# Reordering of the attention-to-feed-forward hand-over on the vector and scalar engines, with an earlier first gate projection on the tensor engine

A Trainium2 kernel in raw Bass, reviewed for correctness before it was run.

## The reference

~~~python
import numpy as np
import jax
import jax.numpy as jnp
def _softmax(x, axis=-1):
    return jax.nn.softmax(x, axis=axis)
def _gelu(x):
    return jax.nn.gelu(x, approximate=True)
def _silu(x):
    return jax.nn.silu(x)
def _sigmoid(x):
    return jax.nn.sigmoid(x)
def _layernorm(x, axis=-1, eps=1e-05):
    m = jnp.mean(x, axis=axis, keepdims=True)
    v = jnp.var(x, axis=axis, keepdims=True)
    return (x - m) / jnp.sqrt(v + eps)
def _scatter_add(tgt, idx, src, axis=0):
    return tgt.at[idx].add(src)
def _segment_sum(src, seg, n):
    return jax.ops.segment_sum(src, seg, n)
kernel_name = 'mk_lm_tower_d1_tok_ids2048_r4_9703bc'
def setup_inputs(seed: int=0):
    np.random.seed(seed)
    _w = jnp.asarray
    def _rec_inputs():
        import jax
        import jax.numpy as jnp
        _rk = jax.random.key(seed)
        x = jax.random.randint(jax.random.fold_in(_rk, 1), (2, 1024), 0, 12564, jnp.int32)
        return x
    x = _rec_inputs()
    def _L0_tok_setup():
        import jax, jax.numpy as jnp
        import numpy as np
        VOCAB, DIM, RANK = (50257, 512, 16)
        ALPHA = 32.0
        SCALING = ALPHA / RANK
        key = jax.random.key(seed)
        k1, k2, k3, k4 = jax.random.split(key, 4)
        input_ids = jax.random.randint(k1, (4, 1024), 0, VOCAB, dtype=jnp.int64)
        W = jax.random.normal(k2, (VOCAB, DIM), dtype=jnp.float32) * 0.02
        lora_A = jax.random.normal(k3, (RANK, VOCAB), dtype=jnp.float32) * 0.02
        lora_B = jax.random.normal(k4, (DIM, RANK), dtype=jnp.float32)
        return {'input_ids': input_ids, 'W': W, 'lora_A': lora_A, 'lora_B': lora_B}
    _L0_tok_all = _L0_tok_setup()
    _L0_tok_in = {k: v for k, v in _L0_tok_all.items() if k in ('W', 'lora_A', 'lora_B')}
    del _L0_tok_all
    def _L0_attn_setup():
        import jax, jax.numpy as jnp
        import numpy as np
        B, N, H = (2, 1024, 512)
        NH, HD = (16, 128)
        BLK = 64
        EPS = 1e-06
        def _lightning_attn(x, slope_rate, w_qkv, w_gate, w_out, norm_w):
            b, n, _ = x.shape
            h, d = (NH, HD)
            nb = n // BLK
            qkv = jax.nn.silu(jnp.einsum('bnf,of->bno', x, w_qkv))
            qkv = qkv.reshape(b, n, h, 3 * d)
            q, k, v = jnp.split(qkv, 3, axis=-1)
            q = q.transpose(0, 2, 1, 3)
            k = k.transpose(0, 2, 1, 3)
            v = v.transpose(0, 2, 1, 3)
            s = slope_rate.astype(jnp.float32)
            arr = jnp.arange(1, BLK + 1, dtype=jnp.float32)
            q_decay = jnp.exp(-s * arr[:, None])
            k_decay = jnp.exp(-s * (BLK - arr)[:, None])
            idx = arr[:, None] - arr[None, :]
            diag_decay = jnp.where(idx >= 0, jnp.exp(-s * idx), 0.0)
            block_decay = jnp.exp(-s * BLK)
            qb = q.reshape(b, h, nb, BLK, d).transpose(2, 0, 1, 3, 4)
            kb = k.reshape(b, h, nb, BLK, d).transpose(2, 0, 1, 3, 4)
            vb = v.reshape(b, h, nb, BLK, d).transpose(2, 0, 1, 3, 4)
            def step(kv, blk):
                qi, ki, vi = blk
                o_inter = jnp.einsum('bhmd,bhde->bhme', qi * q_decay, kv)
                qk = jnp.einsum('bhmd,bhnd->bhmn', qi, ki) * diag_decay
                o_intra = jnp.einsum('bhmn,bhne->bhme', qk, vi)
                kv_new = block_decay * kv + jnp.einsum('bhmd,bhme->bhde', ki * k_decay, vi)
                return (kv_new, o_inter + o_intra)
            kv0 = jnp.zeros((b, h, d, d), dtype=jnp.float32)
            _, out = jax.lax.scan(step, kv0, (qb, kb, vb))
            out = out.transpose(1, 2, 0, 3, 4).reshape(b, h, n, d)
            out = out.transpose(0, 2, 1, 3).reshape(b, n, h * d)
            var = jnp.mean(out * out, axis=-1, keepdims=True)
            out = norm_w * (out * jax.lax.rsqrt(var + EPS))
            gate = jax.nn.sigmoid(jnp.einsum('bnf,of->bno', x, w_gate))
            return jnp.einsum('bno,fo->bnf', gate * out, w_out)
        key = jax.random.key(seed)
        ks = jax.random.split(key, 5)
        scale = 0.02
        x = jax.random.normal(ks[0], (B, N, H), dtype=jnp.float32)
        slopes = (1.0 / 2.0 ** (8.0 * np.arange(1, NH + 1) / NH)).astype(np.float32)
        slope_rate = jnp.asarray(slopes).reshape(NH, 1, 1)
        w_qkv = jax.random.normal(ks[1], (3 * NH * HD, H), dtype=jnp.float32) * scale
        w_gate = jax.random.normal(ks[2], (NH * HD, H), dtype=jnp.float32) * scale
        w_out = jax.random.normal(ks[3], (H, NH * HD), dtype=jnp.float32) * scale
        norm_w = jnp.ones((NH * HD,), dtype=jnp.float32)
        return {'hidden_states': x, 'slope_rate': slope_rate, 'w_qkv': w_qkv, 'w_gate': w_gate, 'w_out': w_out, 'norm_w': norm_w}
    _L0_attn_all = _L0_attn_setup()
    _L0_attn_in = {k: v for k, v in _L0_attn_all.items() if k in ('slope_rate', 'w_qkv', 'w_gate', 'w_out', 'norm_w')}
    del _L0_attn_all
    def _L0_ffn_setup():
        import jax, jax.numpy as jnp
        import numpy as np
        DIM_IN = 512
        DIM_HIDDEN = 2048
        key = jax.random.key(seed)
        k_x, k_g, k_u, k_d = jax.random.split(key, 4)
        s_in = 1.0 / np.sqrt(DIM_IN)
        s_hid = 1.0 / np.sqrt(DIM_HIDDEN)
        x = jax.random.normal(k_x, (4, 512, DIM_IN), dtype=jnp.float32)
        w_gate = jax.random.uniform(k_g, (DIM_HIDDEN, DIM_IN), jnp.float32, -s_in, s_in)
        w_up = jax.random.uniform(k_u, (DIM_HIDDEN, DIM_IN), jnp.float32, -s_in, s_in)
        w_down = jax.random.uniform(k_d, (DIM_IN, DIM_HIDDEN), jnp.float32, -s_hid, s_hid)
        return {'x': x, 'w_gate': w_gate, 'w_up': w_up, 'w_down': w_down}
    _L0_ffn_all = _L0_ffn_setup()
    _L0_ffn_in = {k: v for k, v in _L0_ffn_all.items() if k in ('w_gate', 'w_up', 'w_down')}
    del _L0_ffn_all
    return {'x': x, 'L0_tok_W': _L0_tok_in['W'], 'L0_tok_lora_A': _L0_tok_in['lora_A'], 'L0_tok_lora_B': _L0_tok_in['lora_B'], 'L0_attn_slope_rate': _L0_attn_in['slope_rate'], 'L0_attn_w_qkv': _L0_attn_in['w_qkv'], 'L0_attn_w_gate': _L0_attn_in['w_gate'], 'L0_attn_w_out': _L0_attn_in['w_out'], 'L0_attn_norm_w': _L0_attn_in['norm_w'], 'L0_ffn_w_gate': _L0_ffn_in['w_gate'], 'L0_ffn_w_up': _L0_ffn_in['w_up'], 'L0_ffn_w_down': _L0_ffn_in['w_down']}
def reference(x, L0_tok_W, L0_tok_lora_A, L0_tok_lora_B, L0_attn_slope_rate, L0_attn_w_qkv, L0_attn_w_gate, L0_attn_w_out, L0_attn_norm_w, L0_ffn_w_gate, L0_ffn_w_up, L0_ffn_w_down):
    import jax
    import jax.numpy as jnp
    def _L0_tok_ref(input_ids, W, lora_A, lora_B):
        import jax, jax.numpy as jnp
        import numpy as np
        VOCAB, DIM, RANK = (50257, 512, 16)
        ALPHA = 32.0
        SCALING = ALPHA / RANK
        base = jnp.take(W, input_ids, axis=0)
        a_tok = jnp.take(lora_A, input_ids, axis=1)
        delta = jnp.einsum('rbs,dr->bsd', a_tok, lora_B)
        return base + delta * SCALING
    def _L0_attn_ref(hidden_states, slope_rate, w_qkv, w_gate, w_out, norm_w):
        import jax, jax.numpy as jnp
        import numpy as np
        B, N, H = (2, 1024, 512)
        NH, HD = (16, 128)
        BLK = 64
        EPS = 1e-06
        def _lightning_attn(x, slope_rate, w_qkv, w_gate, w_out, norm_w):
            b, n, _ = x.shape
            h, d = (NH, HD)
            nb = n // BLK
            qkv = jax.nn.silu(jnp.einsum('bnf,of->bno', x, w_qkv))
            qkv = qkv.reshape(b, n, h, 3 * d)
            q, k, v = jnp.split(qkv, 3, axis=-1)
            q = q.transpose(0, 2, 1, 3)
            k = k.transpose(0, 2, 1, 3)
            v = v.transpose(0, 2, 1, 3)
            s = slope_rate.astype(jnp.float32)
            arr = jnp.arange(1, BLK + 1, dtype=jnp.float32)
            q_decay = jnp.exp(-s * arr[:, None])
            k_decay = jnp.exp(-s * (BLK - arr)[:, None])
            idx = arr[:, None] - arr[None, :]
            diag_decay = jnp.where(idx >= 0, jnp.exp(-s * idx), 0.0)
            block_decay = jnp.exp(-s * BLK)
            qb = q.reshape(b, h, nb, BLK, d).transpose(2, 0, 1, 3, 4)
            kb = k.reshape(b, h, nb, BLK, d).transpose(2, 0, 1, 3, 4)
            vb = v.reshape(b, h, nb, BLK, d).transpose(2, 0, 1, 3, 4)
            def step(kv, blk):
                qi, ki, vi = blk
                o_inter = jnp.einsum('bhmd,bhde->bhme', qi * q_decay, kv)
                qk = jnp.einsum('bhmd,bhnd->bhmn', qi, ki) * diag_decay
                o_intra = jnp.einsum('bhmn,bhne->bhme', qk, vi)
                kv_new = block_decay * kv + jnp.einsum('bhmd,bhme->bhde', ki * k_decay, vi)
                return (kv_new, o_inter + o_intra)
            kv0 = jnp.zeros((b, h, d, d), dtype=jnp.float32)
            _, out = jax.lax.scan(step, kv0, (qb, kb, vb))
            out = out.transpose(1, 2, 0, 3, 4).reshape(b, h, n, d)
            out = out.transpose(0, 2, 1, 3).reshape(b, n, h * d)
            var = jnp.mean(out * out, axis=-1, keepdims=True)
            out = norm_w * (out * jax.lax.rsqrt(var + EPS))
            gate = jax.nn.sigmoid(jnp.einsum('bnf,of->bno', x, w_gate))
            return jnp.einsum('bno,fo->bnf', gate * out, w_out)
        return _lightning_attn(hidden_states, slope_rate, w_qkv, w_gate, w_out, norm_w)
    def _L0_ffn_ref(x, w_gate, w_up, w_down):
        import jax, jax.numpy as jnp
        import numpy as np
        DIM_IN = 512
        DIM_HIDDEN = 2048
        gate = jnp.einsum('bsd,hd->bsh', x, w_gate)
        up = jnp.einsum('bsd,hd->bsh', x, w_up)
        gated = jax.nn.silu(gate) * up
        return jnp.einsum('bsh,dh->bsd', gated, w_down)
    h = _L0_tok_ref(x, L0_tok_W, L0_tok_lora_A, L0_tok_lora_B)
    h = h + _L0_attn_ref(_layernorm(h, axis=-1), L0_attn_slope_rate, L0_attn_w_qkv, L0_attn_w_gate, L0_attn_w_out, L0_attn_norm_w)
    h = h + _L0_ffn_ref(_layernorm(h, axis=-1), L0_ffn_w_gate, L0_ffn_w_up, L0_ffn_w_down)
    return h
_drawn_inputs = setup_inputs
def setup_inputs(seed=0):
    import zlib
    import numpy as np
    out = dict(_drawn_inputs(seed))
    spreads = {'L0_attn_norm_w': (1.0, 0.2)}
    factors = {}
    for name, (base, spread) in spreads.items():
        noise = np.random.default_rng([zlib.crc32(name.encode()), seed]).standard_normal(out[name].shape)
        drawn = base * np.exp(spread * noise) if base else spread * noise
        out[name] = jnp.asarray(drawn.astype(out[name].dtype))
    for name, factor in factors.items():
        out[name] = (out[name] * factor).astype(out[name].dtype)
    return out
~~~

## The kernel before

This version passed the check below.

Parts that the change does not touch are left out, as marked.

~~~python
from contextlib import ExitStack
import numpy as np
import concourse.bass as bass
from concourse import mybir
from concourse.alu_op_type import AluOpType as ALU
F32 = mybir.dt.float32
F32R = mybir.dt.float32r
I32 = mybir.dt.int32
ACT = mybir.ActivationFunctionType
P = 128
D = 512
KC = D // P
T = 2048
TILES = T // P
BLOCK = 512
BT = BLOCK // P
BLOCKS = T // BLOCK
SEQ_TILES = 1024 // P
HEADS = 16
INNER = HEADS * P
KINDS = "kqgo"
FFN_KINDS = "kgo"
GROUP = D // P
GROUPS = HEADS // GROUP
CHUNKS = 2048 // P
RANK = 16
PARTS = 96
SCALING = 32.0 / RANK
LN_EPS = 1e-5
RMS_EPS = 1e-6
STEPS = HEADS * BLOCKS
F_STEPS = CHUNKS * BLOCKS
PEELED = BLOCKS - 1
LAST_HEADS = 2
SCANS = SEQ_TILES - 1
SCALE_FIRST, SCALE_REST = (0, 1), (2, 3)
ROOT_OPS = 2 + 3 * 3
ROOT_MAGIC = 0x5F3759DF
LN_OPS = 2 * BT + ROOT_OPS + 2
RMS_OPS = ROOT_OPS
TAB = 2 * P + 1
DMA = 16
# ... lines 43 to 57 left out
def build(nc, ids, table, lora_a, lora_b, slopes, norm_w, attn_w, ffn_w, v_store, out):
    with ExitStack() as ctx:
        def sb(name, shape, dt=F32):
            return ctx.enter_context(nc.sbuf_tensor(name, shape, dt))
        def sem(name):
            return ctx.enter_context(nc.semaphore(name))
# ... lines 64 to 89 left out
        var, newton, rstd, shift = (sb(n, [P, BT]) for n in ("var", "newton", "rstd", "shift"))
        o_var, o_newton, o_r = (sb(n, [P, BT]) for n in ("o_var", "o_newton", "o_r"))
        aT = sb("aT", [PARTS, BLOCK], F32R)
        loraB = sb("loraB", [PARTS, D], F32R)
        b_raw = scores[0:PARTS, :]
        exponent_i = acc[:, TILES - 2, 0:TAB].bitcast(I32)
        A, B, TK, TV, ST, KV, O, Y3 = (
            ctx.enter_context(nc.psum_tensor(f"bank_{n}", [P, BLOCK], F32))
# ... lines 98 to 115 left out
        ss_summed, o_var_ready = sem("ss_summed"), sem("o_var_ready")
        rms_op = sem("rms_op")
        loaded = {n: sem(f"loaded_{n}") for n in KINDS}
        w_hi_done = {n: sem(f"w_hi_done_{n}") for n in KINDS}
        w_ready = {n: sem(f"w_ready_{n}") for n in KINDS}
        v_projected, v_silu = sem("v_projected"), sem("v_silu")
        v_w_used = sem("v_w_used")
        v_stored = [sem(f"v_stored{x}") for x in range(2)]
        v_loaded = [sem(f"v_loaded{x}") for x in range(2)]
        proj = {n: sem(f"proj_{n}") for n in "kqg"}
        sigmoid = {n: sem(f"sigmoid_{n}") for n in "kq"}
        silu = {n: sem(f"silu_{n}") for n in "kq"}
# ... lines 128 to 153 left out
        def late_work(kk):
            early = kk - (LAST_HEADS * BLOCKS - 2)
            return (BLOCKS + early if early >= 0 else None), (early + 1 if early >= -1 else None)
        def first_state(c):
            return 0 if c.second else 1
        def scans(c):
            return SCANS - BT if c.second else BT
        def f_banks(c):
            return (TK, TV) if c.tc % 2 else (A, B)
        turn_banks = (TV, TK, O, Y3)
        late_banks = (O, TK, TV, Y3)
        v_banks = (A, B, ST, KV)
        def f_turn_banks(n):
            return (O, Y3) + ((TK, TV) if n % 2 else (A, B))
        @block.sync
        def _(sp):
# ... lines 170 to 177 left out
            def load(n, src, count):
                wait_apart(sp, w_ready[n], count)
                sp.dma_start(raw[n], src.rearrange("a p n -> (a p) n")).then_inc(loaded[n], DMA)
            with sp.Fori(0, GROUPS) as g:
                for tc in range(BLOCKS):
                    wait_apart(sp, v_silu, TILES * g + BT * (tc + 1))
# ... lines 184 to 188 left out
            with sp.Fori(1, HEADS) as i:
                for x, n in enumerate(KINDS):
                    load(n, attn_w[bass.ds(GROUPS + i, 1), x], GROUPS + i)
            with sp.Fori(0, CHUNKS) as j:
                for x, n in enumerate(FFN_KINDS):
                    load(n, ffn_w[bass.ds(j, 1), x], GROUPS + HEADS + j)
            for t in range(TILES):
                sp.wait_ge(d_added, BT * F_STEPS - TILES + t + 1)
# ... lines 197 to 199 left out
        def _(pool):
# ... lines 201 to 219 left out
            def mask_table(c):
                wait_apart(pool, tab_exp, c.head + 1)
                nc.gpsimd.affine_select(out=decay_qk, in_=decay_qk, compare_op=ALU.is_ge, fill=0.0, base=0,
                                        pattern=[[1, P]], channel_multiplier=-1).then_inc(tab_ready, 1)
# ... lines 224 to 246 left out
            def split_low(n, count):
                pool.wait_ge(w_hi_done[n], count)
                nc.gpsimd.tensor_tensor(w_lo[n][:, :], raw[n][:, :], w_hi[n][:, :].bitcast(F32),
                                        ALU.subtract).then_inc(w_ready[n], 1)
            def slot(i, kk, rms=None):
                c = Step(i, kk)
                if c.tc == 0 and not c.first_ever:
# ... lines 254 to 256 left out
                if c.tc == BLOCKS - 1:
                    split_low("k", GROUPS + c.head + 2)
                pool.wait_ge(silu["q"], c.done)
                nc.gpsimd.tensor_tensor(four(q_dec), four(q), for_each_tile(decay_q), ALU.mult
                                        ).then_inc(q_dec_done, 1)
                if c.tc == BLOCKS - 1:
                    for n in "g" if c.last_head else "qg":
                        split_low(n, GROUPS + c.head + 2)
                if rms is not None:
                    add_scaled(rms)
                if c.tc == 0 and not c.first_ever:
                    split_low("o", GROUPS + c.head + 1)
            for b in range(BLOCKS):
                zero_acc(b)
# ... lines 271 to 278 left out
            add_squares(Step(HEADS - 1, BLOCKS - 1))
            split_low("o", GROUPS + HEADS + 1)
            add_scaled(BLOCKS - 1)
            with pool.Fori(1, CHUNKS) as j:
                for n in FFN_KINDS:
                    split_low(n, GROUPS + HEADS + j + 1)
        @block.scalar
        def _(act):
            def decay_table(c):
                act_waits = (("states", states, SCANS * c.seq), ("masked", masked, c.s), ("q_dec", q_dec_done, c.s))
                if not c.first_ever:
                    for _, used, count in act_waits:
                        wait_apart(act, used, count)
                nc.scalar.activation(tab[:, :], exponent[:, :], ACT.Exp, scale=column(slope, c.head)
                                     ).then_inc(tab_exp, 1)
            def split_high(n, count):
                act.wait_ge(loaded[n], DMA * count)
                nc.scalar.copy(w_hi[n][:, :], raw[n][:, :]).then_inc(w_hi_done[n], 1)
            def normalise(n):
                act.wait_ge(ln_op, LN_OPS * (n + 1))
                for c in range(BT):
                    t = BT * (n % BLOCKS) + c
                    nc.scalar.activation(acc[:, t, :], h[:, t, :], ACT.Identity, scale=rstd[:, c:c + 1],
                                         bias=shift[:, c:c + 1]).then_inc(xn_ready, 1)
            def scale_rest(b):
                act.wait_ge(rms_op, RMS_OPS * (b + 1))
                for c in SCALE_REST:
                    nc.scalar.activation(acc[:, BT * b + c, :], acc[:, BT * b + c, :], ACT.Copy, scale=o_r[:, c:c + 1]
                                         ).then_inc(acc_scaled, 1)
            def xn_high(n, banks):
# ... lines 309 to 353 left out
            def v_block(g, tc):
                first = isinstance(g, int)
                norm, delta = tc + 1, tc + 2
                if first and delta < BLOCKS:
                    lora_high(delta)
                v_tiles(g, tc, (0,))
                if first and delta < BLOCKS:
                    keep_lora_rows(delta)
                v_tiles(g, tc, (1,))
                if first and norm < BLOCKS:
                    normalise(norm)
                v_tiles(g, tc, (2,))
                if first and norm < BLOCKS:
                    xn_high(norm, turn_banks)
                if tc == BLOCKS - 1:
# ... lines 369 to 374 left out
            for tc in range(BLOCKS):
                v_block(0, tc)
            with act.Fori(1, GROUPS) as g:
                for tc in range(BLOCKS):
                    v_block(g, tc)
            def load_v(c):
                act.dma_start(v_toks[:, c.parity, :], v_store[bass.ds(c.head, 1), c.tc].rearrange("a p n -> (a p) n")
                              ).then_inc(v_loaded[c.parity], DMA)
            act.wait_ge(v_stored[0], DMA * GROUPS * BLOCKS // 2)
            act.wait_ge(v_stored[1], DMA)
            load_v(Step(0, 0))
            load_v(Step(0, 1))
            def slot(i, kk, ln=None, rms=None):
                c = Step(i, kk)
                last_ever = c.last_head and c.tc == BLOCKS - 1
                act.wait_ge(proj["k"], c.done)
                if not c.first_ever:
                    act.wait_ge(scored, c.s)
# ... lines 393 to 403 left out
                if c.tc == 0:
                    act.wait_ge(tab_exp, c.head + 1)
                nc.scalar.activation(k_tok[:, :], TK[:, :], ACT.Copy, scale=decay_k).then_inc(k_tok_done, 1)
                act.wait_ge(proj["q"], c.done)
                if not c.first_ever:
                    act.wait_ge(q_dec_done, c.s)
                nc.scalar.activation(q[:, :], A[:, :], ACT.Sigmoid).then_inc(sigmoid["q"], 1)
                if c.tc == BLOCKS - 1:
                    for n in "k" if c.last_head else "kq":
                        split_high(n, GROUPS + c.head + 2)
                if ln is not None:
                    normalise(ln)
                    xn_high(ln, late_banks)
                if rms is not None:
                    scale_rest(rms)
                if c.first_ever:
                    act.wait_ge(v_stored[1], DMA * GROUPS * BLOCKS // 2)
                act.wait_ge(proj["g"], c.done)
                nc.scalar.activation(gate[:, :], B[:, :], ACT.Sigmoid).then_inc(gate_done, 1)
                if c.tc == BLOCKS - 1:
                    split_high("g", GROUPS + c.head + 2)
                if c.tc == 0 and not c.first_ever:
                    act.wait_ge(y_done, BT * c.s)
                    split_high("o", GROUPS + c.head + 1)
            for kk in range(PEELED):
                slot(0, kk)
# ... lines 430 to 432 left out
            for kk in range(PEELED, LAST_HEADS * BLOCKS):
                slot(HEADS - LAST_HEADS, kk, *late_work(kk))
            end = Step(HEADS - 1, BLOCKS - 1)
            o_high(end)
            squares(end)
            def f_silu_of(c):
                act.wait_ge(fg_proj, c.done)
                if not c.first_ever:
                    act.wait_ge(f_mul, c.s)
                nc.scalar.activation(gate[:, :], f_banks(c)[0][:, :], ACT.Silu).then_inc(f_silu, 1)
            def f_high(c):
                act.wait_ge(f_mul, c.done)
                if c.first_ever:
                    act.wait_ge(y_done, BT * STEPS)
                else:
                    act.wait_ge(d_done, BT * c.s)
                nc.scalar.copy(o_hi[:, :], o[:, :]).then_inc(f_hi, 1)
            def f_slot(i, kk, norm=None, turned=None):
                c = Step(i, kk)
                f_silu_of(c)
                if c.first_ever:
                    act.wait_ge(y_done, BT * STEPS)
                    split_high("o", GROUPS + HEADS + 1)
                if norm is not None:
                    normalise(norm)
                if c.first_ever:
                    scale_rest(BLOCKS - 1)
                if turned is not None:
                    xn_high(turned, f_turn_banks(turned))
                if c.tc == BLOCKS - 1 and not c.last_head:
                    split_high("k", GROUPS + HEADS + c.head + 2)
                f_high(c)
                if c.tc == 0 and not c.first_ever:
                    split_high("o", GROUPS + HEADS + c.head + 1)
                if c.tc == BLOCKS - 1 and not c.last_head:
                    act.wait_ge(fu_proj, c.done)
                    split_high("g", GROUPS + HEADS + c.head + 2)
            f_slot(0, 0, norm=BLOCKS + 2)
            f_slot(0, 1, turned=BLOCKS + 2)
            f_slot(0, 2, norm=BLOCKS + 3, turned=BLOCKS + 3)
            with act.Fori(0, CHUNKS - 1) as i:
                for kk in range(PEELED, PEELED + BLOCKS):
                    f_slot(i, kk)
            f_slot(CHUNKS - 1, BLOCKS - 1)
        @block.vector
        def _(dve):
            def add_deltas(n, banks, tiles=range(BT)):
                for c in tiles:
                    t = BT * n + c
                    dve.wait_ge(delta_done, t + 1)
                    dve.wait_ge(gathered[t], DMA)
                    nc.vector.scalar_tensor_tensor(h[:, t, :], banks[c][:, :], SCALING, h[:, t, :],
                                                   ALU.mult, ALU.add).then_inc(h_ready, 1)
            def inverse_root(y, tmp, x, op, ops):
                bits = tmp[:, :].bitcast(I32)
                nc.vector.tensor_scalar(bits, x[:, :].bitcast(I32), 1, None, ALU.logical_shift_right).then_inc(op, 1)
                dve.wait_ge(op, ops + 1)
                nc.vector.tensor_scalar(y[:, :].bitcast(I32), bits, -1.0, float(ROOT_MAGIC), ALU.mult, ALU.add
                                        ).then_inc(op, 1)
                for n in range(ops + 2, ops + ROOT_OPS, 3):
                    dve.wait_ge(op, n)
                    nc.vector.tensor_tensor(tmp[:, :], y[:, :], y[:, :], ALU.mult).then_inc(op, 1)
                    dve.wait_ge(op, n + 1)
                    nc.vector.scalar_tensor_tensor(tmp[:, :], tmp[:, :], -0.5, x[:, :], ALU.mult, ALU.mult
                                                   ).then_inc(op, 1)
                    dve.wait_ge(op, n + 2)
                    nc.vector.scalar_tensor_tensor(y[:, :], tmp[:, :], 1.5, y[:, :], ALU.add, ALU.mult
                                                   ).then_inc(op, 1)
            def rms_factor(n):
                b, ops = n % BLOCKS, RMS_OPS * (n % BLOCKS)
                sums = TV[:, 0:2 * BT].rearrange("p (t a) -> p t a", a=2)[:, :, 0]
                dve.wait_ge(ss_summed, b + 1)
                nc.vector.tensor_scalar(o_var[:, :], sums, 1.0 / INNER, RMS_EPS, ALU.mult, ALU.add
                                        ).then_inc(o_var_ready, 1)
                dve.wait_ge(o_var_ready, b + 1)
                if b:
                    dve.wait_ge(acc_scaled, len(SCALE_REST) * b)
                inverse_root(o_r, o_newton, o_var, rms_op, ops)
            def scale_and_add(b):
                dve.wait_ge(rms_op, RMS_OPS * (b + 1))
                for c in SCALE_FIRST:
                    t = BT * b + c
                    nc.vector.scalar_tensor_tensor(h[:, t, :], acc[:, t, :], o_r[:, c:c + 1], h[:, t, :],
                                                   ALU.mult, ALU.add).then_inc(h_ready, 1)
            def statistics(n, tiles):
                for c in tiles:
                    if n < BLOCKS:
                        dve.wait_ge(h_ready, BT * n + c + 1)
                    elif c in SCALE_FIRST:
                        dve.wait_ge(h_ready, TILES + len(SCALE_FIRST) * (n - BLOCKS) + c + 1)
                    else:
                        dve.wait_ge(h_added, len(SCALE_REST) * (n - BLOCKS) + c - SCALE_REST[0] + 1)
                    if n and not c:
                        dve.wait_ge(ln_op, LN_OPS * n)
                    nc.vector.bn_stats(stats[:, c, :], h[:, BT * (n % BLOCKS) + c, :]).then_inc(ln_op, 1)
            def scale_and_shift(n):
                ops = LN_OPS * n
                if n:
                    dve.wait_ge(xn_ready, BT * n)
                for c in range(BT):
                    dve.wait_ge(ln_op, ops + c + 1)
                    nc.vector.bn_aggr(mv[:, c, :], stats[:, c, :]).then_inc(ln_op, 1)
                ops += 2 * BT
                dve.wait_ge(ln_op, ops)
                nc.vector.tensor_scalar(var[:, :], mv[:, :, 1], LN_EPS, None, ALU.add).then_inc(ln_op, 1)
                dve.wait_ge(ln_op, ops + 1)
                inverse_root(rstd, newton, var, ln_op, ops + 1)
                dve.wait_ge(ln_op, ops + 1 + ROOT_OPS)
                nc.vector.scalar_tensor_tensor(shift[:, :], mv[:, :, 0], -1.0, rstd[:, :], ALU.mult, ALU.mult
                                               ).then_inc(ln_op, 1)
            def xn_low(n, banks):
                cols = slice((n % BLOCKS) * BLOCK, (n % BLOCKS + 1) * BLOCK)
                for kc in range(KC):
# ... lines 546 to 548 left out
            def silu_of(n, c):
                dve.wait_ge(sigmoid[n], c.done)
                x = {"k": k, "q": q}[n]
                nc.vector.tensor_tensor(x[:, :], A[:, :], x[:, :], ALU.mult).then_inc(silu[n], 1)
            def gate_output(p):
                dve.wait_ge(o_done, p.done)
                dve.wait_ge(gate_done, p.done)
                if not p.first_ever:
                    dve.wait_ge(o_hi_done, p.s)
                    dve.wait_ge(o_lo_done, p.s)
                nc.vector.scalar_tensor_tensor(o[:, :], O[:, :], column(normw, p.head), gate[:, :],
                                               ALU.mult, ALU.mult).then_inc(o_gated, 1)
            def o_low(p):
                dve.wait_ge(o_hi_done, p.done)
                nc.vector.tensor_tensor(o_lo[:, :], o[:, :], o_hi[:, :].bitcast(F32), ALU.subtract
                                        ).then_inc(o_lo_done, 1)
            def add_projection(p):
                for c in range(BT):
                    t = BT * p.tc + c
                    dve.wait_ge(y_done, BT * p.s + c + 1)
                    nc.vector.tensor_tensor(acc[:, t, :], y_bank[c][:, :], acc[:, t, :], ALU.add
                                            ).then_inc(y_added, 1)
            def slot(i, kk, ln=None, rms=None):
                c = Step(i, kk)
                silu_of("k", c)
                if not c.first_ever:
                    gate_output(Step(i, kk - 1))
                    if ln is not None:
                        scale_and_add(ln - BLOCKS)
                    o_low(Step(i, kk - 1))
                if ln is not None:
                    statistics(ln, (0, 1))
                silu_of("q", c)
                if ln is not None:
                    statistics(ln, (2, 3))
                    scale_and_shift(ln)
                if not c.first_ever:
                    if isinstance(c.s, int) and c.s <= PEELED:
                        dve.wait_ge(acc_zero, c.s)
                    add_projection(Step(i, kk - 1))
                if rms is not None:
                    rms_factor(BLOCKS + rms)
                if c.tc == 0:
                    dve.wait_ge(tab_ready, c.head + 1)
                if c.first_ever:
                    dve.wait_ge(v_stored[1], DMA * GROUPS * BLOCKS // 2)
                dve.wait_ge(scored, c.done)
                nc.vector.tensor_tensor(four(scores), four(ST), for_each_tile(decay_qk), ALU.mult
                                        ).then_inc(masked, 1)
                dve.wait_ge(kv_done, c.done)
                for n in range(scans(c)):
                    at = n + BT * c.second
                    if at == 0:
                        nc.vector.tensor_copy(state[:, 1, :], tile(KV, 0)).then_inc(states, 1)
                    else:
                        dve.wait_ge(states, SCANS * c.seq + at)
                        nc.vector.scalar_tensor_tensor(state[:, at + 1, :], state[:, at, :], decay_chunk,
                                                       tile(KV, n), ALU.mult, ALU.add).then_inc(states, 1)
                if ln is not None:
                    xn_low(ln, late_banks)
            def split_low(n, count):
                dve.wait_ge(w_hi_done[n], count)
                nc.vector.tensor_tensor(w_lo[n][:, :], raw[n][:, :], w_hi[n][:, :].bitcast(F32), ALU.subtract
                                        ).then_inc(w_ready[n], 1)
            def lora_low(b):
                tiles = slice(BT * b, BT * (b + 1))
# ... lines 615 to 624 left out
            for c in range(BT):
                add_deltas(0, turn_banks, (c,))
                statistics(0, (c,))
            lora_low(1)
            scale_and_shift(0)
            for n in "go":
                split_low(n, 1)
            add_deltas(1, v_banks)
            xn_low(0, turn_banks)
            for ln in range(1, BLOCKS):
                if ln + 1 < BLOCKS:
                    lora_low(ln + 1)
                statistics(ln, range(BT))
                scale_and_shift(ln)
                if ln + 1 < BLOCKS:
                    add_deltas(ln + 1, turn_banks)
                xn_low(ln, turn_banks)
            with dve.Fori(0, GROUPS) as g:
                for n in KINDS:
                    split_low(n, g + 2)
            for kk in range(PEELED):
                slot(0, kk)
            dve.wait_ge(acc_zero, BLOCKS)
            with dve.Fori(0, HEADS - LAST_HEADS) as i:
                for kk in range(PEELED, PEELED + BLOCKS):
                    slot(i, kk)
            for kk in range(PEELED, LAST_HEADS * BLOCKS):
                slot(HEADS - LAST_HEADS, kk, *late_work(kk))
            end = Step(HEADS - 1, BLOCKS - 1)
            gate_output(end)
            scale_and_add(2)
            o_low(end)
            statistics(BLOCKS + 2, range(BT))
            scale_and_shift(BLOCKS + 2)
            add_projection(end)
            def f_multiply(c):
                dve.wait_ge(fu_proj, c.done)
                dve.wait_ge(f_silu, c.done)
                if c.first_ever:
                    dve.wait_ge(o_hi_done, STEPS)
                else:
                    dve.wait_ge(f_hi, c.s)
                    dve.wait_ge(f_lo, c.s)
                nc.vector.tensor_tensor(o[:, :], f_banks(c)[1][:, :], gate[:, :], ALU.mult).then_inc(f_mul, 1)
            def f_low(c):
                dve.wait_ge(f_hi, c.done)
                nc.vector.tensor_tensor(o_lo[:, :], o[:, :], o_hi[:, :].bitcast(F32), ALU.subtract
                                        ).then_inc(f_lo, 1)
            def add_down(p):
                for c in range(BT):
                    t = BT * p.tc + c
                    dve.wait_ge(d_done, BT * p.s + c + 1)
                    nc.vector.tensor_tensor(h[:, t, :], y_bank[c][:, :], h[:, t, :], ALU.add).then_inc(d_added, 1)
            def f_slot(i, kk):
                f_multiply(Step(i, kk))
                add_down(Step(i, kk - 1))
                f_low(Step(i, kk))
            first, second, third = (Step(0, kk) for kk in range(PEELED))
            rms_factor(BLOCKS + 3)
            scale_and_add(3)
            f_multiply(first)
            f_low(first)
            f_multiply(second)
            xn_low(BLOCKS + 2, f_turn_banks(BLOCKS + 2))
            statistics(BLOCKS + 3, range(BT))
            scale_and_shift(BLOCKS + 3)
            add_down(first)
            f_low(second)
            f_multiply(third)
            xn_low(BLOCKS + 3, f_turn_banks(BLOCKS + 3))
            add_down(second)
            f_low(third)
            with dve.Fori(0, CHUNKS - 1) as i:
                for kk in range(PEELED, PEELED + BLOCKS):
                    f_slot(i, kk)
            f_slot(CHUNKS - 1, BLOCKS - 1)
            add_down(Step(CHUNKS - 1, BLOCKS - 1))
        def product(to, w, w_at, x, x_at, start, stop):
            nc.tensor.matmul(to, w[0][w_at], x[0][x_at], start=start, stop=False)
            nc.tensor.matmul(to, w[0][w_at], x[1][x_at], start=False, stop=False)
            return nc.tensor.matmul(to, w[1][w_at], x[0][x_at], start=False, stop=stop)
        def project(to, n, tc):
            cols = slice(tc * BLOCK, (tc + 1) * BLOCK)
            for kc in range(KC):
                last = product(to[:, :], (w_hi[n], w_lo[n]), (slice(None), slice(kc * P, (kc + 1) * P)),
                               (xn_hi, xn_lo), (slice(None), kc, cols), kc == 0, kc == KC - 1)
            return last
        @block.tensor
        def _(pe):
# ... lines 714 to 757 left out
            def v_tile(g, tc, c):
                if tc or not isinstance(g, int):
                    pe.wait_ge(v_silu, TILES * g + BT * (tc - 1) + c + 1)
                for kc in range(KC):
                    if tc == 0 and c == 0:
                        pe.wait_ge(w_ready[KINDS[kc]], g + 1)
                    last = product(v_banks[c][:, :], (xn_hi, xn_lo),
                                   (slice(None), kc, slice((BT * tc + c) * P, (BT * tc + c + 1) * P)),
# ... lines 766 to 769 left out
            def v_block(g, tc):
                first = isinstance(g, int)
                norm, delta = tc + 1, tc + 2
                if first:
                    pe.wait_ge(xn_lo_done, KC * (tc + 1))
                    if tc == 0:
                        pe.wait_ge(h_ready, 2 * BT)
                v_tile(g, tc, 0)
                if first and delta < BLOCKS:
                    turn_lora_rows(delta)
                v_tile(g, tc, 1)
                if first and delta < BLOCKS:
                    pe.wait_ge(aT_ready, delta + 1)
                    deltas(delta, turn_banks)
                v_tile(g, tc, 2)
                if first and norm < BLOCKS:
                    pe.wait_ge(h_ready, BT * min(delta + 1, BLOCKS))
                    turn_xn(norm, turn_banks)
                v_tile(g, tc, 3)
            for tc in range(BLOCKS):
                v_block(0, tc)
            with pe.Fori(1, GROUPS) as g:
                for tc in range(BLOCKS):
                    v_block(g, tc)
# ... lines 794 to 798 left out
                    pe.wait_ge(xn_lo_done, before - KC + 1)
                for c in range(BT):
                    inter = c >= first_state(p)
                    last = nc.tensor.matmul(tile(O, c), tile(v_toks[:, p.parity, :], c), tile(scores, c), start=True, stop=not inter)
                    if inter:
                        last = nc.tensor.matmul(tile(O, c), state[:, c + BT * p.second, :], tile(q_dec, c),
                                                start=False, stop=True)
                last.then_inc(o_done, 1)
            def project_out(p):
                if p.tc == 0:
                    pe.wait_ge(w_ready["o"], GROUPS + p.head + 1)
                pe.wait_ge(o_lo_done, p.done)
                for c in range(BT):
                    if y_bank[c] is O:
                        pe.wait_ge(sq_done, p.done)
                    product(y_bank[c][:, :], (o_hi, o_lo), (slice(None), slice(c * P, (c + 1) * P)),
                            (w_hi["o"], w_lo["o"]), (slice(None), slice(0, D)), True, True).then_inc(y_done, 1)
            def slot(i, kk, ln=None, rms=None, before=0):
                c = Step(i, kk)
                if c.tc == 0:
                    pe.wait_ge(w_ready["k"], GROUPS + c.head + 1)
                if c.first_ever:
                    pe.wait_ge(v_silu, TILES * GROUPS)
                project(A, "k", c.tc).then_inc(proj["k"], 1)
                if not c.first_ever:
                    output(Step(i, kk - 1), before)
                pe.wait_ge(silu["k"], c.done)
                if not c.first_ever:
                    pe.wait_ge(k_tok_done, c.s)
                if before:
                    pe.wait_ge(xn_lo_done, before)
                for n in range(BT):
                    last = nc.tensor.transpose(tile(TK, n), tile(k, n), ident[:, :])
                last.then_inc(k_turned, 1)
                if c.tc == 0:
                    pe.wait_ge(w_ready["q"], GROUPS + c.head + 1)
                project(A, "q", c.tc).then_inc(proj["q"], 1)
                if not c.first_ever:
                    project_out(Step(i, kk - 1))
                if rms is not None:
                    if rms:
                        pe.wait_ge(o_var_ready, rms)
                    sum_squares(rms)
                if c.tc == 0:
                    pe.wait_ge(w_ready["g"], GROUPS + c.head + 1)
                if not c.first_ever:
                    pe.wait_ge(gate_done, c.s)
                project(B, "g", c.tc).then_inc(proj["g"], 1)
                pe.wait_ge(silu["q"], c.done)
                if not c.first_ever:
                    pe.wait_ge(y_added, BT * (c.s - 1) + 1)
                for n in range(BT):
                    last = nc.tensor.matmul(tile(ST, n), tile(k, n), tile(q, n), start=True, stop=True)
                last.then_inc(scored, 1)
                pe.wait_ge(k_tok_done, c.done)
                pe.wait_ge(v_loaded[c.parity], DMA * c.of_parity)
                if not c.first_ever:
                    pe.wait_ge(y_added, BT * c.s)
                for n in range(scans(c)):
                    last = nc.tensor.matmul(tile(KV, n), tile(k_tok, n), tile(v_toks[:, c.parity, :], n), start=True, stop=True)
                last.then_inc(kv_done, 1)
                if ln is not None:
                    pe.wait_ge(o_var_ready, rms + 1)
                    turn_xn(ln, late_banks)
            pe.wait_ge(xn_lo_done, KC * BLOCKS)
            for kk in range(PEELED):
                slot(0, kk)
            with pe.Fori(0, HEADS - LAST_HEADS) as i:
                for kk in range(PEELED, PEELED + BLOCKS):
                    slot(i, kk)
            for kk in range(PEELED, LAST_HEADS * BLOCKS):
                ln, rms = late_work(kk)
                slot(HEADS - LAST_HEADS, kk, ln, rms, before=KC * ln if ln else 0)
            def f_project(c, which, n, done):
                if c.tc == 0:
                    pe.wait_ge(w_ready[n], GROUPS + HEADS + c.head + 1)
                if c.later:
                    pe.wait_ge(f_mul, c.s - 1)
                project(f_banks(c)[which], n, c.tc).then_inc(done, 1)
            def f_down_product(p, turned=None):
                if p.tc == 0:
                    pe.wait_ge(w_ready["o"], GROUPS + HEADS + p.head + 1)
                pe.wait_ge(f_lo, p.done)
                if not p.first_ever:
# ... lines 883 to 888 left out
            def f_slot(i, kk, ln=None):
# ... lines 890 to 895 left out
                if ln is not None:
                    pe.wait_ge(y_added, BT * STEPS)
                    pe.wait_ge(f_mul, c.s)
                    if c.later:
                        pe.wait_ge(d_added, BT * (c.s - 1))
                    turn_xn(ln, f_turn_banks(ln), by_tile=ln % BLOCKS == BLOCKS - 1)
                f_down_product(Step(i, kk - 1), ln)
            end, c = Step(HEADS - 1, BLOCKS - 1), Step(0, 0)
            f_project(c, 0, "k", fg_proj)
            output(end, before=KC * (BLOCKS + 2))
            pe.wait_ge(gate_done, STEPS)
            f_project(c, 1, "g", fu_proj)
            project_out(end)
            pe.wait_ge(k_tok_done, STEPS)
            pe.wait_ge(o_var_ready, BLOCKS - 1)
# ... lines 911 to 918 left out
def kernel(x, L0_tok_W, L0_tok_lora_A, L0_tok_lora_B, L0_attn_slope_rate, L0_attn_w_qkv, L0_attn_w_gate,
# ... lines 920 to 926 left out
    qkv = np.asarray(L0_attn_w_qkv).reshape(HEADS, 3, P, D)
    v_w = qkv[:, 2].reshape(GROUPS, D, KC, P).transpose(0, 2, 3, 1)
    heads_w = np.stack([by_input(qkv[:, 1].reshape(INNER, D)), by_input(qkv[:, 0].reshape(INNER, D)),
                        by_input(L0_attn_w_gate), np.asarray(L0_attn_w_out).T.reshape(HEADS, P, D)], axis=1)
# ... lines 931 to 943 left out
    args = [nc.dram_tensor(n, a.shape, mybir.dt.from_np(a.dtype), kind="ExternalInput").ap()
            for n, a in arrays.items()]
    out = nc.dram_tensor("out", (T, D), F32, kind="ExternalOutput").ap()
    v_store = nc.dram_tensor("v_store", (HEADS, BLOCKS, P, BLOCK), F32, kind="Internal").ap()
# ... lines 948 to 951 left out
~~~

## The change

The change shortens the serial stretch where the last attention step gives way to the feed-forward part. The vector engine multiplies the first feed-forward chunk before it finishes the late layer norm. The RMS factor is split into `mean_square` and `rms_factor`, so that bank TV is released before the last projection is added. The scalar engine scales the last accumulator tiles after its first feed-forward rounding copy. At the very start of attention the tensor engine projects the gate right after k, filling time spent waiting for `silu["k"]`.

~~~diff
--- before.py
+++ after.py
@@ -454,15 +454,15 @@
                     act.wait_ge(y_done, BT * STEPS)
                     split_high("o", GROUPS + HEADS + 1)
                 if norm is not None:
                     normalise(norm)
-                if c.first_ever:
-                    scale_rest(BLOCKS - 1)
                 if turned is not None:
                     xn_high(turned, f_turn_banks(turned))
                 if c.tc == BLOCKS - 1 and not c.last_head:
                     split_high("k", GROUPS + HEADS + c.head + 2)
                 f_high(c)
+                if c.first_ever:
+                    scale_rest(BLOCKS - 1)
                 if c.tc == 0 and not c.first_ever:
                     split_high("o", GROUPS + HEADS + c.head + 1)
                 if c.tc == BLOCKS - 1 and not c.last_head:
                     act.wait_ge(fu_proj, c.done)
@@ -497,18 +497,18 @@
                                                    ).then_inc(op, 1)
                     dve.wait_ge(op, n + 2)
                     nc.vector.scalar_tensor_tensor(y[:, :], tmp[:, :], 1.5, y[:, :], ALU.add, ALU.mult
                                                    ).then_inc(op, 1)
-            def rms_factor(n):
-                b, ops = n % BLOCKS, RMS_OPS * (n % BLOCKS)
+            def mean_square(b):
                 sums = TV[:, 0:2 * BT].rearrange("p (t a) -> p t a", a=2)[:, :, 0]
                 dve.wait_ge(ss_summed, b + 1)
                 nc.vector.tensor_scalar(o_var[:, :], sums, 1.0 / INNER, RMS_EPS, ALU.mult, ALU.add
                                         ).then_inc(o_var_ready, 1)
+            def rms_factor(b):
                 dve.wait_ge(o_var_ready, b + 1)
                 if b:
                     dve.wait_ge(acc_scaled, len(SCALE_REST) * b)
-                inverse_root(o_r, o_newton, o_var, rms_op, ops)
+                inverse_root(o_r, o_newton, o_var, rms_op, RMS_OPS * b)
             def scale_and_add(b):
                 dve.wait_ge(rms_op, RMS_OPS * (b + 1))
                 for c in SCALE_FIRST:
                     t = BT * b + c
@@ -586,9 +586,10 @@
                     if isinstance(c.s, int) and c.s <= PEELED:
                         dve.wait_ge(acc_zero, c.s)
                     add_projection(Step(i, kk - 1))
                 if rms is not None:
-                    rms_factor(BLOCKS + rms)
+                    mean_square(rms)
+                    rms_factor(rms)
                 if c.tc == 0:
                     dve.wait_ge(tab_ready, c.head + 1)
                 if c.first_ever:
                     dve.wait_ge(v_stored[1], DMA * GROUPS * BLOCKS // 2)
@@ -650,14 +651,8 @@
                     slot(i, kk)
             for kk in range(PEELED, LAST_HEADS * BLOCKS):
                 slot(HEADS - LAST_HEADS, kk, *late_work(kk))
             end = Step(HEADS - 1, BLOCKS - 1)
-            gate_output(end)
-            scale_and_add(2)
-            o_low(end)
-            statistics(BLOCKS + 2, range(BT))
-            scale_and_shift(BLOCKS + 2)
-            add_projection(end)
             def f_multiply(c):
                 dve.wait_ge(fu_proj, c.done)
                 dve.wait_ge(f_silu, c.done)
                 if c.first_ever:
@@ -679,14 +674,21 @@
                 f_multiply(Step(i, kk))
                 add_down(Step(i, kk - 1))
                 f_low(Step(i, kk))
             first, second, third = (Step(0, kk) for kk in range(PEELED))
-            rms_factor(BLOCKS + 3)
+            gate_output(end)
+            scale_and_add(2)
+            o_low(end)
+            statistics(BLOCKS + 2, range(BT))
+            f_multiply(first)
+            scale_and_shift(BLOCKS + 2)
+            mean_square(3)
+            add_projection(end)
+            f_low(first)
+            rms_factor(3)
+            xn_low(BLOCKS + 2, f_turn_banks(BLOCKS + 2))
             scale_and_add(3)
-            f_multiply(first)
-            f_low(first)
             f_multiply(second)
-            xn_low(BLOCKS + 2, f_turn_banks(BLOCKS + 2))
             statistics(BLOCKS + 3, range(BT))
             scale_and_shift(BLOCKS + 3)
             add_down(first)
             f_low(second)
@@ -819,9 +821,12 @@
                     pe.wait_ge(w_ready["k"], GROUPS + c.head + 1)
                 if c.first_ever:
                     pe.wait_ge(v_silu, TILES * GROUPS)
                 project(A, "k", c.tc).then_inc(proj["k"], 1)
-                if not c.first_ever:
+                if c.first_ever:
+                    pe.wait_ge(w_ready["g"], GROUPS + 1)
+                    project(B, "g", c.tc).then_inc(proj["g"], 1)
+                else:
                     output(Step(i, kk - 1), before)
                 pe.wait_ge(silu["k"], c.done)
                 if not c.first_ever:
                     pe.wait_ge(k_tok_done, c.s)
@@ -838,13 +843,13 @@
                 if rms is not None:
                     if rms:
                         pe.wait_ge(o_var_ready, rms)
                     sum_squares(rms)
-                if c.tc == 0:
-                    pe.wait_ge(w_ready["g"], GROUPS + c.head + 1)
-                if not c.first_ever:
+                if not c.first_ever:
+                    if c.tc == 0:
+                        pe.wait_ge(w_ready["g"], GROUPS + c.head + 1)
                     pe.wait_ge(gate_done, c.s)
-                project(B, "g", c.tc).then_inc(proj["g"], 1)
+                    project(B, "g", c.tc).then_inc(proj["g"], 1)
                 pe.wait_ge(silu["q"], c.done)
                 if not c.first_ever:
                     pe.wait_ge(y_added, BT * (c.s - 1) + 1)
                 for n in range(BT):
~~~

## The check

The check is the build for the chip, then a run in the instruction-level simulator with its race detector on. The run must end, and the outputs must be finite and agree with the reference within bounds. The ways it can end:

A. it passes
B. a data race: two accesses to the same memory (SBUF, PSUM or DRAM) that nothing orders, a PSUM bank conflict among them
C. a semaphore race: a wait that different increments can meet, or an increment or clear that is not ordered with a wait and can change what the wait sees
D. deadlock or hang: instructions wait on each other for ever, whether the build finds the cycle, the simulator stops, or the run times out
E. NaN or inf turns up in an output or on the way
F. wrong values: finite, but they differ from the reference by more than the check allows
G. a read of memory that was never written or still holds another tile's data, or an access out of bounds
H. the build refuses the kernel: no space, an operand or instruction that the hardware rules do not allow, or a check of the builder such as low-precision accumulation
I. the chip stops the program with an error

## The review, before the run

**First gate projection (PE).** In `slot(0, 0)`, `project(B, "g", ...)` moves ahead of the wait on `silu["k"]`.
- B was a V bank. `pe.wait_ge(v_silu, TILES * GROUPS)` (64) still precedes the projection.
- The weight wait is still 5. The vector engine's `split_low(n, g + 2)` for g = 0..3 reaches 5 without needing slot 0.
- Nothing else in that slot uses B, and `proj["g"]` is still incremented once per step. Later slots keep their waits. Safe.

**Split of the RMS factor.** `mean_square(b)` rewrites `o_var`.
- Its last reader is `inverse_root` for b-1. `scale_and_add(2)` waits `rms_op` 33 before `mean_square(3)`.
- `sum_squares(3)` follows `project_out(end)` on PE and depends on the squares of O, not on `add_projection(end)`. Waiting for `ss_summed` 4 first therefore makes no cycle.
- `o_var_ready` 4 now comes earlier, still after the TV read.
- `rms_factor(3)` waits `acc_scaled` 6, which `scale_rest(2)` supplied. `rms_op` 44 still follows `add_projection(end)`, so ACT and DVE read finished `acc` tiles 12 to 15.

**Cycles at the hand-over.**
- ACT runs `f_silu` 1, `normalise(6)`, `f_high(first)`, then `scale_rest(3)`.
- DVE runs `f_multiply(first)`, `scale_and_shift(6)`, `mean_square(3)`, `add_projection(end)`, `f_low(first)`, `rms_factor(3)`, `xn_low(6)`.
- `f_low(first)` needs `f_hi` 1, which now precedes the wait for `rms_op` 44, so there is no cycle.
- `normalise(6)` needs `ln_op` 147. The LN group is 4+4+1+11+1 = 21 increments, unchanged.
- `xn_low(6)` needs the second ACT slot. That slot needs `fg_proj` 2, `f_mul` 1 and `turn_xn(6)`, whose `y_added` and `f_mul` counts are already met.
- `statistics(7)` needs `h_ready` 23 and 24 and `h_added` 7 and 8, all supplied by then.

**Buffers of the first feed-forward chunk.**
- `gate`: the multiply waits `f_silu` 1. B: it waits `fu_proj` 1.
- `o_hi`: `f_high` waits `y_done` for all steps. `o_lo`: `f_low` waits `f_hi`, which carries the same order.

**Buffer `o`, the place deserving least trust.** `o_low(end)` on DVE reads `o`. `f_multiply(first)` on DVE now overwrites it, with only four `bn_stats` between.
- The first-ever branch waits only `dve.wait_ge(o_hi_done, STEPS)`. That covers ACT's read by `o_high(end)`, not the vector engine's own read.
- Later steps wait both `f_hi` and `f_lo`, and `gate_output` waits `o_lo_done`.
- In the old order `add_projection(end)` stood between and waited `y_done`. PE reaches `y_done` only after `pe.wait_ge(o_lo_done, p.done)`, so the order was inherited. The new order removes it.
- No remaining wait replaces it. `fu_proj` 1 is issued before `project_out(end)`. `f_silu` 1 and `o_hi_done` 64 come from ACT without `o_lo_done`. `h_ready` 21 and 22 come from `scale_and_add(2)`, before `o_low(end)`. `h_added` 5 and 6 come from Pool.
- So `o_low(end)` reading `o[:, :]` and `f_multiply(first)` writing it are ordered only by position in the vector queue. An in-order pipe would probably still give right numbers. A detector that wants completion before conflicting reuse, on the same engine too, reports a write after an unfinished read. The Trainium skill's VectorE page says the drain between vector instructions is not a data-visibility fence, although what it measured is read-after-write. The uncertainty is whether the detector exempts a same-engine write-after-read.

**Numerics, shapes and space.** No arithmetic, shape or allocation changes. `rms_factor(b)` receives the same b the old modulo produced. No new unwritten reads.

Chances: A 0.39, B 0.50, C 0.03, D 0.04, E 0.01, F 0.01, G 0.01, H 0.005, I 0.005.

Forecast: B.

## The result

The version failed with a data race.

~~~text
RaceCondition: Single-core race (core 0)
WRITE(work) without proper synchronization with prior op READ(work) which is DVE instruction #1029, but this WRITE is only synchronized with DVE instructions through #1028.
Prior Instruction I-2116 : DVE TensorTensor wait:S[o_hi_done]>=64 out=[dt.float32r@o_lo_set:[[512, 128], [1, 512]]] in=[dt.float32@work_set+2560:[[4096, 128], [1, 512]], dt.float32@o_hi_set:[[512, 128], [1, 512]]] op=AluOpType.subtract  update:S[o_lo_done]++1
Current Instruction I-2129 : DVE TensorTensor wait:S[o_hi_done]>=64 out=[dt.float32@work_set+2560:[[4096, 128], [1, 512]]] in=[dt.float32@bank_b_set:[[512, 128], [1, 512]], dt.float32@work_set+3072:[[4096, 128], [1, 512]]] op=AluOpType.mult  update:S[f_mul]++1
~~~

## The repair

A later version passed the same check. Against the failing version:

~~~diff
--- before.py
+++ after.py
@@ -651,18 +651,19 @@
                     slot(i, kk)
             for kk in range(PEELED, LAST_HEADS * BLOCKS):
                 slot(HEADS - LAST_HEADS, kk, *late_work(kk))
             end = Step(HEADS - 1, BLOCKS - 1)
             def f_multiply(c):
                 dve.wait_ge(fu_proj, c.done)
                 dve.wait_ge(f_silu, c.done)
                 if c.first_ever:
                     dve.wait_ge(o_hi_done, STEPS)
+                    dve.wait_ge(o_lo_done, STEPS)
                 else:
                     dve.wait_ge(f_hi, c.s)
                     dve.wait_ge(f_lo, c.s)
                 nc.vector.tensor_tensor(o[:, :], f_banks(c)[1][:, :], gate[:, :], ALU.mult).then_inc(f_mul, 1)
             def f_low(c):
                 dve.wait_ge(f_hi, c.done)
                 nc.vector.tensor_tensor(o_lo[:, :], o[:, :], o_hi[:, :].bitcast(F32), ALU.subtract
                                         ).then_inc(f_lo, 1)
             def add_down(p):
@@ -816,45 +817,42 @@
                     product(y_bank[c][:, :], (o_hi, o_lo), (slice(None), slice(c * P, (c + 1) * P)),
                             (w_hi["o"], w_lo["o"]), (slice(None), slice(0, D)), True, True).then_inc(y_done, 1)
             def slot(i, kk, ln=None, rms=None, before=0):
                 c = Step(i, kk)
                 if c.tc == 0:
                     pe.wait_ge(w_ready["k"], GROUPS + c.head + 1)
                 if c.first_ever:
                     pe.wait_ge(v_silu, TILES * GROUPS)
                 project(A, "k", c.tc).then_inc(proj["k"], 1)
-                if c.first_ever:
-                    pe.wait_ge(w_ready["g"], GROUPS + 1)
-                    project(B, "g", c.tc).then_inc(proj["g"], 1)
-                else:
+                if not c.first_ever:
                     output(Step(i, kk - 1), before)
                 pe.wait_ge(silu["k"], c.done)
                 if not c.first_ever:
                     pe.wait_ge(k_tok_done, c.s)
                 if before:
                     pe.wait_ge(xn_lo_done, before)
                 for n in range(BT):
                     last = nc.tensor.transpose(tile(TK, n), tile(k, n), ident[:, :])
                 last.then_inc(k_turned, 1)
                 if c.tc == 0:
                     pe.wait_ge(w_ready["q"], GROUPS + c.head + 1)
                 project(A, "q", c.tc).then_inc(proj["q"], 1)
                 if not c.first_ever:
                     project_out(Step(i, kk - 1))
                 if rms is not None:
                     if rms:
                         pe.wait_ge(o_var_ready, rms)
                     sum_squares(rms)
-                if not c.first_ever:
-                    if c.tc == 0:
-                        pe.wait_ge(w_ready["g"], GROUPS + c.head + 1)
+                if c.tc == 0:
+                    pe.wait_ge(w_ready["g"], GROUPS + c.head + 1)
+                if not c.first_ever:
                     pe.wait_ge(gate_done, c.s)
-                    project(B, "g", c.tc).then_inc(proj["g"], 1)
+                project(B, "g", c.tc).then_inc(proj["g"], 1)
                 pe.wait_ge(silu["q"], c.done)
                 if not c.first_ever:
                     pe.wait_ge(y_added, BT * (c.s - 1) + 1)
                 for n in range(BT):
                     last = nc.tensor.matmul(tile(ST, n), tile(k, n), tile(q, n), start=True, stop=True)
                 last.then_inc(scored, 1)
                 pe.wait_ge(k_tok_done, c.done)
                 pe.wait_ge(v_loaded[c.parity], DMA * c.of_parity)
                 if not c.first_ever:
~~~

## Which parts matter

Each of these was run through the same check:

- only the part of the repair at lines 660 to 660 (from `else:`) of the failing version: passed the check
- only the part of the repair at lines 825 to 828 (from `if c.first_ever:`) of the failing version: deadlocked ("DeadlockException: Deadlock detected! / simulate(): machine quiescent with 11 timeline(s) still parked — deadlock: /   core 0 I-1499: parked on SemWait { wait: SyncWait { sync_type: semaphore, id: 171, ant_name: Some("sigmoid_k"), wait_mode: sem_ge_imm, wait_value: Some(2), wait_reg: None }, receive_overhead_ns: 7 }")
- only the part of the repair at lines 847 to 851 (from `if not c.first_ever:`) of the failing version: failed with a data race ("PsumBankConflict: PSUM bank conflict (core 0): Activation READ(bank_b) and the earlier PE WRITE(bank_b) both use PSUM bank 1, partitions 0-31, and nothing orders them: the earlier instruction is PE instruction #909 and engine Activation is only synchronized with PE instructions through #904. Two engines may not access one 2048-byte PSUM bank within the same 32-partition quadrant at the same time, reads included and whether or not their bytes overlap (here partitions 0-127 on PE and 0-127 on Activation): the bank is one single-ported RAM per partition and")

## Why

**Fault.** `f_multiply(first)` overwrites `o` on the vector engine, and no wait covers that engine's own earlier read of `o` in `o_low(end)`.

The message identifies both instructions.
- The prior one subtracts `o_hi_set` from `work_set+2560` into `o_lo_set` and waits `o_hi_done` for 64. Since `STEPS` = 16 × 4 = 64, it is `o_low(end)`.
- The current one multiplies `bank_b_set` by `work_set+3072` into `work_set+2560` and increments `f_mul`. It is `f_multiply(first)`, whose first-ever branch is `dve.wait_ge(o_hi_done, STEPS)`.
- The address `work_set+2560` is `o` in both.

**Why the old order passed.** `add_projection(end)` stood between the two and waits `y_done` for 253 to 256. PE raises those counts in `project_out(end)`, after `pe.wait_ge(o_lo_done, p.done)` with 64. The read was therefore known to be complete, by way of PE. The change moved `f_multiply(first)` ahead of `add_projection(end)`, and that indirect order was lost.

**Why the message stops at #1028.** Between the read and the write, the vector engine waits only on these:
- `statistics(BLOCKS + 2, ...)` waits `h_ready` for 21 and 22. The first 16 come from `add_deltas`, then two from each `scale_and_add`, so the 22nd is the second multiply of `scale_and_add(2)`. In code order that is the instruction just before `o_low(end)`, which fits #1028 before #1029.
- It also waits `ln_op` for 126 and `h_added` for 5 and 6. Neither depends on `o_low(end)`.
- `fu_proj` 1 is raised by a PE projection issued before `project_out(end)`.
- `f_silu` 1 is raised before ACT's wait on `y_done`.
- `o_hi_done` 64 covers ACT's read of `o` only.

**Repair.** The line `dve.wait_ge(o_lo_done, STEPS)` removes the fault, and applied alone it passed. `o_low` raises `o_lo_done` once per step, so 64 is reached only when `o_low(end)` completes. This is a real order, not a silenced check. It matches what `gate_output` and the `else:` branch already do. It cannot block for ever: `o_low(end)` is ahead in the same queue and needs only `o_hi_done`.

**Unrelated lines.** The two `slot` hunks on PE only put the first gate projection back in its old place. The run with the wait alone kept the early projection and passed, so that move was sound. The hunks are halves of one move, and each half breaks the kernel alone.
- With only lines 825 to 828, the first step has no gate projection. In code order, ACT's `act.wait_ge(proj["g"], c.done)` in its first slot comes before its second-step k sigmoid. On the vector engine, `silu_of("k", c)` opens the second slot and waits `sigmoid_k` for 2. PE's next gate projection lies in its second slot, behind `pe.wait_ge(silu["k"], c.done)`. So the vector engine waits for ACT, ACT for PE, and PE for the vector engine. Only the `sigmoid_k` waiter is printed; the rest is read from the code.
- With only lines 847 to 851, the first step projects into B twice. ACT's wait is met by the first projection, and nothing orders its read of `bank_b` against the second, which gives the PSUM bank conflict.

**Not settled.** The failing run stopped at this report, and nothing shows what values it would have produced.

## On a chip

Probably only the checker objects, but no chip run is shown. The Trainium skill's VectorE page says that a drain of the pipeline follows each vector operation, yet denies that the drain is a data-visibility fence; its measured failures are read-after-write, and one intervening vector operation removed them. Here the hazard is write-after-read with four `bn_stats` in between, a case the page does not measure.

## The review in hindsight

The review was right and named the exact pair, `o_low(end)` against `f_multiply(first)`. The deciding step was to ask what had ordered them before the move: `add_projection(end)`, through `y_done`, PE and `o_lo_done`. It then went through the waits left in the new order (`fu_proj`, `f_silu`, `o_hi_done`, `h_ready`, `h_added`), leaving out `ln_op` for 126, which does not help either. Its remark that `h_ready` 21 and 22 come from before `o_low(end)` accounts for the tool's #1028.

It left 0.39 on a pass because of "whether the detector exempts a same-engine write-after-read". The run settles that it does not. The code leaned that way already: `dve.wait_ge(o_lo_done, p.s)` and `dve.wait_ge(f_lo, c.s)` are vector-engine waits on the vector engine's own reads before it rewrites `o`.

Its finding that the early gate projection is safe was confirmed by the run that kept it and passed.

## What to carry to other kernels

When an instruction is moved earlier, list the waits it jumps over and follow each through the other engines to see which buffer reuse it was ordering. A wait for one engine's result may also be the only proof that this engine's own earlier read has finished. In this run the race detector did not accept queue position as order for a write after a read on the same engine; it wanted a wait, direct or by way of other engines, that shows the read to have completed. Compare the first-trip branch with the steady-state branch: a semaphore waited on in one and missing from the other needs a reason.
